# A change to a kernel

A Trainium2 kernel in raw Bass. Each change is traced through the code before it is run; then its result is given, and at the end why.

## The inputs

From the reference program:

~~~python
kernel_name = 'mk_rec_standalone_d1_rec_r8_5ce131'
_drawn_inputs = setup_inputs
def setup_inputs(seed: int=0):
    np.random.seed(seed)
    _w = jnp.asarray
    def _rec_inputs():
        import jax
        import jax.numpy as jnp
        _rk = jax.random.key(seed)
        r_inputs = -0.00171016 + 1.00035 * jax.random.normal(jax.random.fold_in(_rk, 1), (512, 40, 32), jnp.float32)
        return r_inputs
    r_inputs = _rec_inputs()
    def _L0_rec_setup():
        import jax, jax.numpy as jnp
        import numpy as np
        B, F0, K = (256, 40, 32)
        CIN_SIZE = [200, 200]
        def _cin(inputs, params):
            Bb, F0_, Kk = inputs.shape
            res = inputs
            outs = []
            for wq, wk, wv, cw in params:
                x0_wk = inputs * wk
                x0_wv = inputs * wv
                xi_wq = res * wq
                phi = jnp.einsum('bfk,bgk->bkfg', x0_wk, xi_wq)
                alpha = jax.nn.softmax(phi, axis=2)
                x = alpha * jnp.transpose(x0_wv, (0, 2, 1))[:, :, :, None]
                x = x.reshape(Bb, Kk, -1)
                out = jnp.einsum('bkc,cj->bjk', x, cw[0])
                outs.append(out)
                res = out
            cat = jnp.concatenate(outs, axis=1)
            return cat.sum(axis=-1)
        key = jax.random.key(seed)
        ks = jax.random.split(key, 1 + 4 * len(CIN_SIZE))
        field_num = [F0] + CIN_SIZE
        d = {'inputs': jax.random.normal(ks[0], (B, F0, K), dtype=jnp.float32)}
        for i in range(len(CIN_SIZE)):
            d[f'wq{i}'] = jax.random.normal(ks[1 + 4 * i], (1, field_num[i], K), dtype=jnp.float32) * 0.05
            d[f'wk{i}'] = jax.random.normal(ks[2 + 4 * i], (1, F0, K), dtype=jnp.float32) * 0.05
            d[f'wv{i}'] = jax.random.normal(ks[3 + 4 * i], (1, F0, K), dtype=jnp.float32) * 0.05
            lim = (6.0 / (F0 * field_num[i] + field_num[i + 1])) ** 0.5
            d[f'cw{i}'] = jax.random.uniform(ks[4 + 4 * i], (1, F0 * field_num[i], field_num[i + 1]), minval=-lim, maxval=lim, dtype=jnp.float32)
        return d
    _L0_rec_all = _L0_rec_setup()
    _L0_rec_in = {k: v for k, v in _L0_rec_all.items() if k in ('wq0', 'wk0', 'wv0', 'cw0', 'wq1', 'wk1', 'wv1', 'cw1')}
    del _L0_rec_all
    return {'r_inputs': r_inputs, 'L0_rec_wq0': _L0_rec_in['wq0'], 'L0_rec_wk0': _L0_rec_in['wk0'], 'L0_rec_wv0': _L0_rec_in['wv0'], 'L0_rec_cw0': _L0_rec_in['cw0'], 'L0_rec_wq1': _L0_rec_in['wq1'], 'L0_rec_wk1': _L0_rec_in['wk1'], 'L0_rec_wv1': _L0_rec_in['wv1'], 'L0_rec_cw1': _L0_rec_in['cw1']}
def setup_inputs(seed=0):
    import zlib
    import numpy as np
    out = dict(_drawn_inputs(seed))
    spreads = {}
    factors = {'L0_rec_wq0': 8.0, 'L0_rec_wk0': 8.0, 'L0_rec_wq1': 64.0, 'L0_rec_wk1': 64.0}
    for name, (base, spread) in spreads.items():
        noise = np.random.default_rng([zlib.crc32(name.encode()), seed]).standard_normal(out[name].shape)
        drawn = base * np.exp(spread * noise) if base else spread * noise
        out[name] = jnp.asarray(drawn.astype(out[name].dtype))
    for name, factor in factors.items():
        out[name] = (out[name] * factor).astype(out[name].dtype)
    return out
~~~

## The kernel

This version passes the check below. Parts that the changes do not touch are left out, as marked.

~~~python
import concourse.bass as bass
from concourse import mybir
from contextlib import ExitStack
B, F, K, J = 512, 40, 32, 200
G = J
P = 128
TILES = B * K // P
BT = P // K
KH = 16
U = P // KH
FA, FB = 5, 8
GU = 4
NA = 6
C0 = F * F
CH0 = 124
NCH0 = -(-C0 // CH0)
C1, CH1 = F * G, 125
NCH1 = C1 // CH1
# ... lines 19 to 26 stand in the diff
    with ExitStack() as ctx:
        def sb(name, shape, dt=f32):
            return ctx.enter_context(nc.sbuf_tensor(name, shape, dt))
        def pb(name, shape):
            return ctx.enter_context(nc.psum_tensor(name, shape, f32))
        def sem(name):
            return ctx.enter_context(nc.semaphore(name))
        a_parts = nc.dram_tensor("a_parts", (3, P, TILES * F), bf16, kind="Internal").ap()
        q_parts = nc.dram_tensor("q_parts", (2, 5, P, G), bf16, kind="Internal").ap()
        z_dram = nc.dram_tensor("z_dram", (B, F, G), f32, kind="Internal").ap()
        xt0 = sb("xt0", [P, F])
        xu = sb("xu", [P, 2, U * FA])
        w_sb = sb("w_sb", [P, 5, G])
        wvu = sb("wvu", [P, 2, FA])
        wv_mask = sb("wv_mask", [P, 2, FA, FB])
        fbm = sb("fbm", [P, FB])
        cw0_sb = sb("cw0_sb", [P, NCH0, J])
        big = sb("big", [P, NCH1, J])
        ident = sb("ident", [P, P])
        dga = sb("dga", [P, KH], bf16)
        ones_f = sb("ones_f", [P, 32])
        bck = sb("bck", [P, GU, P])
        ones_k = sb("ones_k", [P, 32])
        amx = sb("amx", [P, TILES])
        amn = sb("amn", [P, TILES])
        E = sb("E", [P, 4, FA, GU * G])
        a_rep = sb("a_rep", [NA * KH, 2, U * FA, FB], bf16)
        a_diag = sb("a_diag", [P, 2, U * FA, KH, FB], bf16)
        q_st = sb("q_st", [P, 2, U, G], bf16)
        q_out = sb("q_out", [P, 2, 5, G], bf16)
# ... lines 57 to 71 stand in the diff
        xr = E[:].rearrange("p s a g -> p (s a g)")[:, 0:NX]
        a_hi = bigf[:, NX:NX + NX // 2].bitcast(bf16)
        a_md = bigf[:, NX + NX // 2:2 * NX].bitcast(bf16)
        a_lo = bigf[:, 2 * NX:2 * NX + NX // 2].bitcast(bf16)
        psA = pb("psA", [P, 3, 512])
        psS = pb("psS", [P, 512])
        psB = pb("psB", [P, 512])
        psZ = pb("psZ", [P, 512])
        psM = pb("psM", [P, 2, 512])
        loaded = sem("loaded")
        loaded_x = sem("loaded_x")
        loaded_x0 = sem("loaded_x0")
        loaded_cw1 = sem("loaded_cw1")
        prep = sem("prep")
        a_split = sem("a_split")
        a_stored = sem("a_stored")
        mask_ready = sem("mask_ready")
        diag_zeroed = sem("diag_zeroed")
        a_loaded = sem("a_loaded")
        a_built = sem("a_built")
        v_built = sem("v_built")
        q_split = sem("q_split")
        q_stored = sem("q_stored")
        q_loaded = sem("q_loaded")
        arg_done = sem("arg_done")
        exp_done = sem("exp_done")
        sum_done = sem("sum_done")
        recip_done = sem("recip_done")
        spread_done = sem("spread_done")
        norm_done = sem("norm_done")
        z_done = sem("z_done")
        z_copied = sem("z_copied")
# ... lines 104 to 109 stand in the diff
        w0_done = sem("w0_done")
        y0_done = sem("y0_done")
        misc_done = sem("misc_done")
        misc_used = sem("misc_used")
        q_chain = sem("q_chain")
        q_read = sem("q_read")
        ks_stored = sem("ks_stored")
        z_loaded = [sem(f"z_loaded{n}") for n in range(2)]
        f_tr = sem("f_tr")
        f_cp = sem("f_cp")
        f_mm = sem("f_mm")
# ... lines 121 to 135 stand in the diff
            sp.dma_start(xr, x_rows).then_inc(loaded_x, 16)
            sp.dma_start(w_sb[:], w_rows).then_inc(loaded_x, 16)
            sp.dma_start(xt0[:], x_rows[:, 0:F]).then_inc(loaded_x0, 16)
            for dst, src in ((ident[:], ident_d), (dga[:], diag_a), (ones_f[:], sum_f), (bck[:], bcast_k), (ones_k[:], sum_k),
                             (fbm[:], fb_mask), (wvu[:], wv_units)):
                sp.dma_start(dst, src).then_inc(loaded, 16)
            sp.dma_start(cw0_sb[0:CH0, 0:NCH0 - 1, :], cw0[0:CH0 * (NCH0 - 1)].rearrange("(c p) j -> p c j", p=CH0)).then_inc(loaded, 16)
            sp.dma_start(cw0_sb[0:C0 - CH0 * (NCH0 - 1), NCH0 - 1, :], cw0[CH0 * (NCH0 - 1):C0]).then_inc(loaded, 16)
            sp.wait_ge(a_split, 3)
            for n, part in enumerate((a_hi, a_md, a_lo)):
# ... lines 146 to 160 stand in the diff
                sp.wait_ge(q_split, t + 1)
                sp.dma_start(q_parts[s].rearrange("n p g -> p n g"), q_out[:, s]).then_inc(q_stored, 16)
                sp.wait_ge(q_stored, (t + 1) * 16)
                for n, part in enumerate((0, 0, 0, 1, 1, 2, 3, 4)):
                    src = q_parts[s, part].rearrange("(u k) g -> k u g", k=KH)
                    sp.dma_start(q_st[n * KH:(n + 1) * KH, s], src).then_inc(q_loaded, 16)
# ... lines 167 to 190 stand in the diff
                for fa in range(FA):
# ... lines 192 to 202 stand in the diff
            for h in range(2):
                sp.wait_ge(z_stored[h], 16 * FA * TILES)
            zb = E[:].rearrange("p (n s) a g -> p n (s a g)", n=2)
            for n in range(B // P):
                if n > 1:
                    sp.wait_ge(f_tr, (n - 1) * NCH1 // 4)
                sp.dma_start(zb[:, n % 2], z_dram[n * P:(n + 1) * P].rearrange("b f g -> b (f g)")).then_inc(z_loaded[n % 2], 16)
            for n in range(B // P):
                sp.wait_ge(f_out, n + 1)
                sp.dma_start(out[n * P:(n + 1) * P, J:2 * J], w0[:, n * J:(n + 1) * J]).then_inc(out_stored, 16)
            sp.wait_ge(out_stored, 16 * (B // P))
        @block.tensor
        def _(pe):
            def arg_chunk(n, c, hs, s):
                fa, p = divmod(c, 2)
                bank = ARG_BANK[c]
                if not (isinstance(n, int) and n == 0 and c < 3):
                    pe.wait_ge(exp_done, n * CHUNKS + c - ARG_BACK[c] + 1)
                for j in range(2):
                    u = GU * hs + 2 * p + j
                    mm = nc.tensor.matmul(psA[:, bank, j * G:(j + 1) * G], a_diag[:, s, u * FA + fa].rearrange("p k b -> p (k b)"),
                                          q_st[:, s, u, :], start=True, stop=True)
                mm.then_inc(arg_done, 1)
            def group_ready(n, t, hs):
                if hs == 0:
                    pe.wait_ge(q_loaded, 16 * 8 * (t + 1))
                    pe.wait_ge(a_built, t + 1)
            def sums(i, e):
                pe.wait_ge(exp_done, (i + 1) * CHUNKS)
                pe.wait_ge(recip_done, i)
                for fa in range(FA):
                    for u in range(GU):
                        mm = nc.tensor.matmul(psS[32 * u:32 * u + 32, 0:G], ones_f[:], E[:, e, fa, u * G:(u + 1) * G],
                                              start=fa == 0, stop=fa == FA - 1)
                mm.then_inc(sum_done, 1)
            def spread(i, p):
                pe.wait_ge(recip_done, i + 1)
                pe.wait_ge(norm_done, 2 * i + p)
                for j in range(2):
                    mm = nc.tensor.matmul(psB[:, j * G:(j + 1) * G], bck[:, 2 * p + j, :], rS[:], start=True, stop=True)
                mm.then_inc(spread_done, 1)
            def ksum(i, b, h, s, e):
                pe.wait_ge(norm_done, 2 * i + b + 1)
                if b == 0:
                    pe.wait_ge(z_copied, i)
                for kh in range(2):
                    u = 2 * b + kh
                    for fa in range(FA):
                        q = min(fa, 3)
                        mm = nc.tensor.matmul(psZ[32 * q:32 * q + 32, b * G:(b + 1) * G], v_st[:, s, GU * h + u, fa, :],
                                              E[:, e, fa, u * G:(u + 1) * G],
                                              start=kh == 0 and fa < 4, stop=kh == 1 and fa != 3)
                if b == 1:
                    mm.then_inc(z_done, 1)
            def misc_free(T, j):
                if not (isinstance(T, int) and 6 * T + j < 2):
                    pe.wait_ge(misc_used, 6 * T + j - 1)
            def l0_transpose(T, j):
                if j == 0:
                    pe.wait_ge(y0_done, T + 1)
                misc_free(T, j)
                for c in range(4 * j, min(4 * j + 4, NCH0)):
                    n = min(CH0, C0 - c * CH0)
                    mm = nc.tensor.transpose(psM[0:n, j % 2, (c % 4) * P:(c % 4 + 1) * P], w0[:, c * CH0:c * CH0 + n], ident[:])
                mm.then_inc(misc_done, 1)
            def l0_product(T, c0, c1):
                if c0 == 0:
                    misc_free(T, 4)
                pe.wait_ge(misc_used, 6 * T + min((c1 - 1) // 4, 3) + 1)
                for c in range(c0, c1):
                    n = min(CH0, C0 - c * CH0)
                    mm = nc.tensor.matmul(psM[:, 0, 0:J], y0T[0:n, c, :], cw0_sb[0:n, c, :], start=c == 0, stop=c == NCH0 - 1)
                if c1 == NCH0:
                    mm.then_inc(misc_done, 1)
            def l0_ksum(T):
# ... lines 278 to 284 stand in the diff
                    prev = not (isinstance(i, int) and i == 0)
                    before = (1, 1 - s, 2 * (1 - s) + 1) if h == 0 else (0, s, 2 * s)
                    args = nxt or h == 0
                    nh, ns = 1 - h, s if h == 0 else 1 - s
                    def chunks(*cs):
                        if args:
                            for c in cs:
                                arg_chunk(i + 1, c, nh, ns)
                    if prev:
                        spread(i - 1, 0)
                    if args:
                        group_ready(i + 1, t + 1, nh)
                    chunks(0, 1)
                    sums(i, 2 * s + h)
                    if prev:
                        spread(i - 1, 1)
                    chunks(2, 3)
                    if sbk and h == 0:
                        l0_transpose(T, 0)
                        l0_transpose(T, 1)
                    if sbk and h == 1:
                        l0_product(T, 6, 9)
                    chunks(4, 5)
                    if prev:
                        ksum(i - 1, 0, *before)
                    if sbk and h == 0:
                        l0_transpose(T, 2)
                        l0_transpose(T, 3)
                    if sbk and h == 1:
                        l0_product(T, 9, NCH0)
                    chunks(6, 7)
                    if sbk and h == 0:
                        l0_product(T, 0, 3)
                    if sbk and h == 1:
                        l0_ksum(T)
                    if prev:
                        ksum(i - 1, 1, *before)
                    chunks(8, 9)
                    if sbk and h == 0:
                        l0_product(T, 3, 6)
            pe.wait_ge(loaded, 16 * N_CONST)
            for T in range(SB_LEAD):
                for j in range(4):
                    l0_transpose(T, j)
                l0_product(T, 0, NCH0)
                l0_ksum(T)
            group_ready(0, 0, 0)
            pe.wait_ge(diag_zeroed, 1)
# ... lines 333 to 344 stand in the diff
            spread(last, 1)
            ksum(last, 0, 1, (TILES - 1) % 2, last % 4)
            ksum(last, 1, 1, (TILES - 1) % 2, last % 4)
            zb = E[:].rearrange("p (n s) a g -> p n (s a g)", n=2)
            pe.wait_ge(loaded_cw1, 16)
            for n in range(B // P):
                pe.wait_ge(z_loaded[n % 2], 16 * (n // 2 + 1))
                def product(r):
                    pe.wait_ge(f_cp, n * NCH1 // 4 + r + 1)
                    for c in range(4 * r, 4 * r + 4):
                        mm = nc.tensor.matmul(psZ[:, 0:J], y0T[0:CH1, (c % 8), :], big[0:CH1, c, :], start=c == 0, stop=c == NCH1 - 1)
                    mm.then_inc(f_mm, 1)
                for r in range(NCH1 // 4):
                    m = n * NCH1 // 4 + r
                    if m >= 2:
                        pe.wait_ge(f_cp, m - 1)
                    for c in range(4 * r, 4 * r + 4):
                        mm = nc.tensor.transpose(psM[0:CH1, r % 2, (c % 4) * P:(c % 4 + 1) * P], zb[:, n % 2, c * CH1:(c + 1) * CH1], ident[:])
                    mm.then_inc(f_tr, 1)
                    if r == 0 and n:
                        pe.wait_ge(f_out, n)
                    if r:
                        product(r - 1)
                product(NCH1 // 4 - 1)
        @block.scalar
        def _(act):
            def exps(n, e, cs):
                for c in cs:
                    act.wait_ge(arg_done, n * CHUNKS + c + 1)
                    if c == 0 and not (isinstance(n, int) and n < 4):
# ... lines 375 to 383 stand in the diff
                    nc.scalar.copy(y0T[0:C0 - CH0 * 12, 12, :], psM[0:C0 - CH0 * 12, 1, 0:P]).then_inc(misc_used, 1)
                else:
                    nc.scalar.copy(y0T[0:CH0, 4 * j:4 * j + 4, :].rearrange("p c n -> p (c n)"), psM[0:CH0, j % 2, :]).then_inc(misc_used, 1)
            def out_copy(T):
                act.wait_ge(misc_done, 6 * T + 5)
                if not (isinstance(T, int) and T == 0):
                    act.wait_ge(q_read, T)
# ... lines 391 to 404 stand in the diff
                    args = nxt or h == 0
                    e = (2 * s + h + 1) % 4
                    def chunks(*cs):
                        if args:
                            exps(i + 1, e, cs)
                    chunks(0, 1, 2, 3)
# ... lines 411 to 418 stand in the diff
                        chunk_copy(T, 3)
                    if sbk and h == 1:
                        out_copy(T)
                    chunks(6, 7)
                    if sbk and h == 1:
                        ks_copy(T, s)
# ... lines 425 to 433 stand in the diff
                    ks_copy(T - 1, T - 1)
            exps(0, 0, range(CHUNKS))
            tiles_of(act, body)
            z_copy(2 * TILES - 1, 0, TILES - 1)
            for m in range(B // P * NCH1 // 4):
                act.wait_ge(f_tr, m + 1)
                if m >= 2:
                    act.wait_ge(f_mm, m - 1)
                nc.scalar.copy(y0T[0:CH1, 4 * (m % 2):4 * (m % 2) + 4, :].rearrange("p c n -> p (c n)"),
                               psM[0:CH1, m % 2, :]).then_inc(f_cp, 1)
        @block.gpsimd
        def _(pool):
            pool.wait_ge(loaded, 16 * N_CONST)
            nc.gpsimd.memset(v_st[:], 0.0).then_inc(mask_ready, 1)
            for kh in range(2):
                nc.gpsimd.tensor_tensor(wv_mask[:, kh], wvu[:, kh].unsqueeze(2).to_broadcast((P, FA, FB)),
                                        fbm[:].unsqueeze(1).to_broadcast((P, FA, FB)), ALU.mult).then_inc(mask_ready, 1)
            for s in range(2):
                pool.wait_ge(mask_ready, 3 + s)
                nc.gpsimd.tensor_copy(a_diag[NA * KH:P, s], dga[NA * KH:P].unsqueeze(1).unsqueeze(3).to_broadcast(
# ... lines 454 to 460 stand in the diff
                nc.gpsimd.tensor_tensor(a_diag[0:NA * KH, s],
# ... lines 462 to 467 stand in the diff
                vt = v_st[:, s].rearrange("p (b h) a c -> p h b a c", h=2)
                for kh in range(2):
                    for lo, hi, col in ((0, 4, 0), (4, 5, FB)):
                        last = nc.gpsimd.tensor_tensor(vt[:, kh, :, lo:hi, col:col + FB],
# ... lines 472 to 500 stand in the diff
            def w(n, width):
                return w_sb[:, n, 0:width]
            dve.wait_ge(loaded_x, 32)
            x3 = xr.rearrange("p (t f) -> p t f", f=F)
            a3 = a1.rearrange("p (t f) -> p t f", f=F)
            v = nc.vector
            v.tensor_tensor(a3, x3, w(3, F).unsqueeze(1).to_broadcast((P, TILES, F)), ALU.mult).then_inc(prep, 1)
            dve.wait_ge(prep, 1)
            v.tensor_reduce(amx[:], a3, AX.X, ALU.max).then_inc(prep, 1)
            v.tensor_reduce(amn[:], a3, AX.X, ALU.min).then_inc(prep, 1)
            v.tensor_copy(a_hi, a1).then_inc(a_split, 1)
            dve.wait_ge(a_split, 1)
            v.tensor_tensor(a1, a1, a_hi, ALU.subtract).then_inc(prep, 1)
            dve.wait_ge(prep, 4)
            v.tensor_copy(a_md, a1).then_inc(a_split, 1)
            dve.wait_ge(a_split, 2)
# ... lines 517 to 531 stand in the diff
                dve.wait_ge(ew_step, EW_STEPS * T + 5)
# ... lines 533 to 556 stand in the diff
                v.tensor_scalar(m, q, amx[:, bass.ds(T, 1)], None, ALU.mult).then_inc(q_chain, 1)
                v.tensor_copy(q_out[:, s, 0, :], q).then_inc(q_chain, 1)
                dve.wait_ge(q_chain, at + 3)
                v.scalar_tensor_tensor(out=m, in0=q, scalar=amn[:, bass.ds(T, 1)], in1=m, op0=ALU.mult, op1=ALU.max).then_inc(q_chain, 1)
                v.tensor_tensor(r, q, q_out[:, s, 0, :], ALU.subtract).then_inc(q_chain, 1)
                dve.wait_ge(q_chain, at + 5)
# ... lines 563 to 572 stand in the diff
                dve.sem_inc(q_read, 1)
            def recip(i):
                dve.wait_ge(sum_done, i + 1)
                dve.wait_ge(spread_done, 2 * i)
                v.reciprocal(rS[:], psS[:, 0:G]).then_inc(recip_done, 1)
            def normalise(i, p, e):
# ... lines 579 to 609 stand in the diff
                normalise(2 * TILES - 1, p, (2 * TILES - 1) % 4)
            for n in range(B // P):
                dve.wait_ge(f_mm, (n + 1) * NCH1 // 4)
                v.tensor_copy(w0[:, n * J:(n + 1) * J], psZ[:, 0:J]).then_inc(f_out, 1)
def kernel(r_inputs, L0_rec_wq0, L0_rec_wk0, L0_rec_wv0, L0_rec_cw0, L0_rec_wq1, L0_rec_wk1, L0_rec_wv1, L0_rec_cw1):
    import numpy as np
    import ml_dtypes
    import concourse.bacc as bacc
    from concourse.bass_utils import run_bass_kernel_spmd
    x = np.asarray(r_inputs)
    c = np.ascontiguousarray
    rows = x.transpose(0, 2, 1).reshape(TILES, P, F)
    x_rows = c(rows.transpose(1, 0, 2).reshape(P, TILES * F))
    x_units = c(x.reshape(TILES, BT, FA, FB, 2, KH).transpose(5, 3, 0, 1, 4, 2).reshape(P, TILES * U * FA))
    w_rows = np.zeros((P, 5, G), np.float32)
    for n, wt in enumerate((L0_rec_wq0, L0_rec_wk0, L0_rec_wv0, L0_rec_wk1, L0_rec_wq1)):
        wt = np.asarray(wt)[0].T
        w_rows[:, n, :wt.shape[1]] = np.tile(wt, (BT, 1))
    wv_units = c(np.asarray(L0_rec_wv1)[0].reshape(FA, FB, 2, KH).transpose(3, 1, 2, 0).reshape(P, 2, FA))
    p = np.arange(P)
    ident = np.eye(P, dtype=np.float32)
    diag_a = (p[:, None] % KH == np.arange(KH)).astype(np.float32)
    diag_a[NA * KH:] *= -1
    sum_f = (p[:, None] // FB == np.arange(32) % KH).astype(np.float32)
    bcast_k = np.zeros((P, GU, P), np.float32)
    for u in range(GU):
        bcast_k[32 * u + p // FB, u, p] = 1
    sum_k = (p[:, None] // K == np.arange(32)).astype(np.float32)
    fb_mask = (p[:, None] % FB == np.arange(FB)).astype(np.float32)
    arrays = {
        "x_rows": x_rows, "x_units": x_units, "w_rows": w_rows, "wv_units": wv_units,
        "cw0": c(np.asarray(L0_rec_cw0)[0]), "cw1": c(np.asarray(L0_rec_cw1)[0]),
        "ident_d": ident, "diag_a": diag_a.astype(ml_dtypes.bfloat16), "sum_f": sum_f, "bcast_k": bcast_k,
        "sum_k": sum_k, "fb_mask": fb_mask,
    }
    nc = bacc.Bacc("TRN2", target_bir_lowering=False, num_devices=1)
    args = {n: nc.dram_tensor(n, a.shape, mybir.dt.from_np(a.dtype), kind="ExternalInput").ap() for n, a in arrays.items()}
    out = nc.dram_tensor("out", (B, 2 * J), mybir.dt.float32, kind="ExternalOutput").ap()
    cin_kernel(nc, *args_in_order(args), out)
# ... lines 649 to 653 left out
~~~

## The check

Each version is built for the chip and then run in the instruction-level simulator with its race detector on. The run must end, and the outputs must be finite and agree with the reference within bounds. A version can fail by a data race, a semaphore race, a deadlock, NaN or inf, wrong values, a read of memory that it has not written, or a refusal by the build. The simulator fills memory that was never written with NaN and refuses most reads of bytes that still belong to an earlier tile.

## Change 1, to the kernel above

~~~diff
--- before.py
+++ after.py
@@ -19,8 +19,8 @@
 CHUNKS = FA * 2
 ARG_BANK = [0, 1, 2, 0, 1, 2, 0, 1, 2, 1]
 ARG_BACK = [4, 2, 4, 3, 3, 3, 3, 3, 3, 2]
-EW_LEAD, SB_LEAD = 3, 2
-EW_STEPS, Q_STEPS = 8, 11
+A_LEAD, EW_LEAD, SB_LEAD = 4, 3, 2
+EW_STEPS, Q_STEPS = 7, 11
 def cin_kernel(nc, x_rows, x_units, w_rows, wv_units, cw0, cw1, ident_d, diag_a, sum_f, bcast_k, sum_k, fb_mask, out):
     f32, bf16 = mybir.dt.float32, mybir.dt.bfloat16
     ALU, ACT, AX = mybir.AluOpType, mybir.ActivationFunctionType, mybir.AxisListType
@@ -57,15 +57,14 @@
         v_st = sb("v_st", [P, 2, U, FA, 32])
         rS = sb("rS", [P, G])
         zS = sb("zS", [P, 2, 2 * G])
-        ks = sb("ks", [BT, 2, J])
-        s0 = sb("s0", [P, 10, F])
+        ks = sb("ks", [BT, J])
+        s0 = sb("s0", [P, 2, 6, F])
         s0m = sb("s0m", [P, 2])
-        arg0 = sb("arg0", [P, C0])
+        arg0 = sb("arg0", [P, 2, C0])
         w0 = sb("w0", [P, C0])
         y0T = sb("y0T", [P, NCH0, P])
         o0 = sb("o0", [P, J])
-        qf = sb("qf", [P, 4, G])
-        a0, q0, v0, m0, t0, sum0, rec0 = (s0[:, n, :] for n in range(7))
+        qf = sb("qf", [P, 3, G])
         bigf = big[:].rearrange("p c j -> p (c j)")
         NX = TILES * F
         a1 = bigf[:, 0:NX]
@@ -104,6 +103,7 @@
         z_stored = [sem(f"z_stored{h}") for h in range(2)]
         ew_step = sem("ew_step")
         prod0 = sem("prod0")
+        sum0_done = sem("sum0_done")
         arg0_done = sem("arg0_done")
         exp0_done = sem("exp0_done")
         recip0_done = sem("recip0_done")
@@ -121,15 +121,15 @@
         f_out = sem("f_out")
         out_stored = sem("out_stored")
         block = ctx.enter_context(nc.Block())
-        NLOOP = (TILES - 4) // 2
+        NLOOP = (TILES - 6) // 2
         def tiles_of(engine, body):
             for t in range(2):
-                body(t, t, True, True, True, True)
+                body(t, t, True, True, True, True, True)
             with engine.Fori(1, NLOOP) as pair:
                 for s in range(2):
-                    body(pair * 2 + s, s, True, True, True, True)
+                    body(pair * 2 + s, s, True, True, True, True, True)
             for t in range(2 * NLOOP, TILES):
-                body(t, t % 2, t + EW_LEAD < TILES, t + SB_LEAD < TILES, t + 1 < TILES, t + EW_LEAD + 1 < TILES)
+                body(t, t % 2, t + A_LEAD < TILES, t + EW_LEAD < TILES, t + SB_LEAD < TILES, t + 2 < TILES, t + 1 < TILES)
         N_CONST = 9
         @block.sync
         def _(sp):
@@ -146,15 +146,11 @@
                 sp.dma_start(a_parts[n], part).then_inc(a_stored, 16)
             sp.wait_ge(a_stored, 48)
             sp.dma_start(big[0:CH1], cw1.rearrange("(c p) j -> p c j", p=CH1)).then_inc(loaded_cw1, 16)
-            def load_a(t, s, used=None):
+            def load_a(t, s, t_now=None):
                 sp.dma_start(xu[:, s], x_units[:, bass.ds(t * U * FA, U * FA)]).then_inc(a_loaded, 16)
                 for n, part in enumerate((0, 1, 2, 0, 1, 0)):
-                    if n == 1 and used is not None:
-                        sp.wait_ge(arg_done, used)
-                    if n == 2 and used is not None:
-                        sp.wait_ge(q_loaded, 128 * t)
-                    if n == 3 and used is not None:
-                        sp.wait_ge(ks_stored, 16 * (t - 1 + SB_LEAD))
+                    if n == 3 and t_now is not None:
+                        sp.wait_ge(ks_stored, 16 * (t_now + 1))
                     src = a_parts[part, :, bass.ds(t * F, F)].rearrange("(u k) f -> k u f", k=KH)
                     sp.dma_start(a_rep[n * KH:(n + 1) * KH, s].rearrange("p (u a) b -> p u (a b)", u=U), src).then_inc(a_loaded, 16)
             def move_q(t, s):
@@ -167,24 +163,35 @@
             def load_x0(T):
                 sp.dma_start(xt0[:], x_rows[:, bass.ds(T * F, F)]).then_inc(loaded_x0, 16)
             load_a(0, 0)
-            for T in range(1, EW_LEAD + 1):
+            for T in range(1, A_LEAD + 1):
+                if T == A_LEAD:
+                    for n in range(SB_LEAD):
+                        sp.wait_ge(misc_used, 6 * (n + 1))
+                        sp.dma_start(out[n * BT:(n + 1) * BT, 0:J], ks[:]).then_inc(ks_stored, 16)
+                        if n == 0:
+                            move_q(0, 0)
+                            sp.wait_ge(ks_stored, 16)
                 sp.wait_ge(ew_step, EW_STEPS * (T - 1) + 3)
                 load_x0(T)
-            move_q(0, 0)
-            def body(t, s, ew, sbk, nxt, more_x):
+            sp.wait_ge(a_built, 1)
+            load_a(1, 1)
+            def body(t, s, eA, eB, sbk, nx2, nxt):
                 if nxt:
-                    sp.wait_ge(v_built, t)
-                    load_a(t + 1, 1 - s, 2 * CHUNKS * t)
                     move_q(t + 1, 1 - s)
+                if not (isinstance(t, int) and t == 0):
+                    store_z(2 * t - 1, 0)
+                if eA and not (isinstance(t, int) and t + A_LEAD + 1 >= TILES):
+                    sp.wait_ge(ew_step, EW_STEPS * (t + A_LEAD) + 3)
+                    load_x0(t + A_LEAD + 1)
+                if nx2:
+                    sp.wait_ge(a_built, t + 2)
+                    load_a(t + 2, s, t)
+                store_z(2 * t, 1)
                 if sbk:
+                    if not nx2:
+                        sp.wait_ge(ks_stored, 16 * (t + 1))
                     sp.wait_ge(misc_used, 6 * (t + SB_LEAD + 1))
-                    sp.dma_start(out[bass.ds((t + SB_LEAD) * BT, BT), 0:J], ks[:, s]).then_inc(ks_stored, 16)
-                if more_x:
-                    sp.wait_ge(ew_step, EW_STEPS * (t + EW_LEAD) + 3)
-                    load_x0(t + EW_LEAD + 1)
-                for h in range(2):
-                    if not (isinstance(t, int) and 2 * t + h < 1):
-                        store_z(2 * t + h - 1, h)
+                    sp.dma_start(out[bass.ds((t + SB_LEAD) * BT, BT), 0:J], ks[:]).then_inc(ks_stored, 16)
             def store_z(i, h):
                 sp.wait_ge(z_copied, i + 1)
                 zd = z_dram[bass.ds(2 * i, 2)]
@@ -192,11 +199,6 @@
                     row = 32 * fa if fa < 4 else 96 + FB
                     sp.dma_start(zd[:, fa * FB:(fa + 1) * FB, :].rearrange("b f g -> f b g"),
                                  zS[row:row + FB, h].rearrange("f (b g) -> f b g", b=2)).then_inc(z_stored[h], 16)
-            for t in range(SB_LEAD):
-                sp.wait_ge(misc_used, 6 * (t + 1))
-                if t:
-                    sp.wait_ge(ks_stored, 16 * t)
-                sp.dma_start(out[t * BT:(t + 1) * BT, 0:J], ks[:, t % 2]).then_inc(ks_stored, 16)
             tiles_of(sp, body)
             store_z(2 * TILES - 1, 0)
             sp.wait_ge(ks_stored, 16 * TILES)
@@ -278,7 +280,7 @@
                 misc_free(T, 5)
                 pe.wait_ge(misc_used, 6 * T + 5)
                 nc.tensor.matmul(psM[0:32, 1, 0:J], ones_k[:], o0[:], start=True, stop=True).then_inc(misc_done, 1)
-            def body(t, s, ew, sbk, nxt, more_x):
+            def body(t, s, eA, eB, sbk, nx2, nxt):
                 T = t + SB_LEAD
                 for h in range(2):
                     i = 2 * t + h
@@ -333,12 +335,12 @@
             pe.wait_ge(v_built, 1)
             for c in range(CHUNKS):
                 arg_chunk(0, c, 0, 0)
-            def body_v(t, s, ew, sbk, nxt, more_x):
+            def body_v(t, s, eA, eB, sbk, nx2, nxt):
                 if nxt:
                     pe.wait_ge(v_built, t + 1)
                 else:
                     pe.wait_ge(v_built, TILES)
-                body(t, s, ew, sbk, nxt, more_x)
+                body(t, s, eA, eB, sbk, nx2, nxt)
             tiles_of(pe, body_v)
             last = 2 * TILES - 1
             spread(last, 0)
@@ -375,9 +377,9 @@
                         act.wait_ge(z_done, n - 3)
                     nc.scalar.activation(E[:, e, c // 2, (c % 2) * 2 * G:(c % 2 + 1) * 2 * G], psA[:, ARG_BANK[c], 0:2 * G],
                                          ACT.Exp).then_inc(exp_done, 1)
-            def exp0(T):
+            def exp0(T, s):
                 act.wait_ge(arg0_done, T + 1)
-                nc.scalar.activation(arg0[:], arg0[:], ACT.Exp).then_inc(exp0_done, 1)
+                nc.scalar.activation(arg0[:, s], arg0[:, s], ACT.Exp).then_inc(exp0_done, 1)
             def chunk_copy(T, j):
                 act.wait_ge(misc_done, 6 * T + j + 1)
                 if j == 3:
@@ -391,14 +393,13 @@
                 nc.scalar.copy(o0[:], psM[:, 0, 0:J]).then_inc(misc_used, 1)
             def ks_copy(T, s):
                 act.wait_ge(misc_done, 6 * T + 6)
-                if not (isinstance(T, int) and T < 2):
-                    act.wait_ge(ks_stored, 16 * (T - 1))
-                nc.scalar.copy(ks[:, s], psM[0:BT, 1, 0:J]).then_inc(misc_used, 1)
+                act.wait_ge(ks_stored, 16 * T)
+                nc.scalar.copy(ks[:], psM[0:BT, 1, 0:J]).then_inc(misc_used, 1)
             def z_copy(i, h, n):
                 act.wait_ge(z_done, i + 1)
                 act.wait_ge(z_stored[h], 16 * FA * n)
                 nc.scalar.copy(zS[:, h], psZ[:, 0:2 * G]).then_inc(z_copied, 1)
-            def body(t, s, ew, sbk, nxt, more_x):
+            def body(t, s, eA, eB, sbk, nx2, nxt):
                 T = t + SB_LEAD
                 for h in range(2):
                     i = 2 * t + h
@@ -411,8 +412,6 @@
                     if sbk and h == 0:
                         chunk_copy(T, 0)
                         chunk_copy(T, 1)
-                    if ew and h == 1:
-                        exp0(t + EW_LEAD)
                     chunks(4, 5)
                     if sbk and h == 0:
                         chunk_copy(T, 2)
@@ -425,9 +424,11 @@
                     chunks(8, 9)
                     if not (isinstance(i, int) and i == 0):
                         z_copy(i - 1, h, t if h else t - 1)
-            for T in range(EW_LEAD):
-                exp0(T)
-                if T:
+                    if eA and h == 1:
+                        exp0(t + A_LEAD, s)
+            for T in range(A_LEAD):
+                exp0(T, T % 2)
+                if 1 <= T <= SB_LEAD:
                     for j in range(4):
                         chunk_copy(T - 1, j)
                     out_copy(T - 1)
@@ -454,7 +455,7 @@
                     (2 * KH, U * FA, KH, FB))).then_inc(mask_ready, 1)
             pool.wait_ge(mask_ready, 5)
             nc.gpsimd.sem_inc(diag_zeroed, 1)
-            def build(t, s):
+            def build_a(t, s):
                 pool.wait_ge(a_loaded, 16 * (NA + 1) * (t + 1))
                 if not (isinstance(t, int) and t < 2):
                     pool.wait_ge(arg_done, 2 * CHUNKS * (t - 1))
@@ -462,6 +463,8 @@
                                         a_rep[:, s].unsqueeze(2).to_broadcast((NA * KH, U * FA, KH, FB)),
                                         dga[0:NA * KH].unsqueeze(1).unsqueeze(3).to_broadcast((NA * KH, U * FA, KH, FB)),
                                         ALU.mult).then_inc(a_built, 1)
+            def build_v(t, s):
+                pool.wait_ge(a_loaded, 16 * (NA + 1) * (t + 1))
                 if not (isinstance(t, int) and t < 2):
                     pool.wait_ge(z_done, 2 * (t - 1))
                 xt = xu[:, s].rearrange("p (b h a) -> p h b a", h=2, a=FA)
@@ -472,29 +475,34 @@
                                                        xt[:, kh, :, lo:hi].unsqueeze(3).to_broadcast((P, U // 2, hi - lo, FB)),
                                                        wv_mask[:, kh, lo:hi].unsqueeze(1).to_broadcast((P, U // 2, hi - lo, FB)), ALU.mult)
                 last.then_inc(v_built, 1)
-            def product0(T):
+            def product0(T, s):
                 pool.wait_ge(ew_step, EW_STEPS * T + 3)
-                if not (isinstance(T, int) and T == 0):
-                    pool.wait_ge(y0_done, T)
-                nc.gpsimd.tensor_tensor(arg0[:].rearrange("p (f g) -> p f g", f=F), a0.unsqueeze(2).to_broadcast((P, F, F)),
-                                        q0.unsqueeze(1).to_broadcast((P, F, F)), ALU.mult).then_inc(prod0, 1)
-            def weights0(T):
+                if not (isinstance(T, int) and T < 2):
+                    pool.wait_ge(y0_done, T - 1)
+                nc.gpsimd.tensor_tensor(arg0[:, s].rearrange("p (f g) -> p f g", f=F), s0[:, s, 0].unsqueeze(2).to_broadcast((P, F, F)),
+                                        s0[:, s, 1].unsqueeze(1).to_broadcast((P, F, F)), ALU.mult).then_inc(prod0, 1)
+            def weights0(T, s):
                 pool.wait_ge(recip0_done, T + 1)
                 if not (isinstance(T, int) and T == 0):
                     pool.wait_ge(misc_done, 6 * T - 2)
-                nc.gpsimd.tensor_tensor(w0[:].rearrange("p (f g) -> p f g", f=F), v0.unsqueeze(2).to_broadcast((P, F, F)),
-                                        rec0.unsqueeze(1).to_broadcast((P, F, F)), ALU.mult).then_inc(w0_done, 1)
-            for T in range(EW_LEAD):
-                product0(T)
-                weights0(T)
-            build(0, 0)
-            def body(t, s, ew, sbk, nxt, more_x):
-                if ew:
-                    product0(t + EW_LEAD)
+                nc.gpsimd.tensor_tensor(w0[:].rearrange("p (f g) -> p f g", f=F), s0[:, s, 2].unsqueeze(2).to_broadcast((P, F, F)),
+                                        s0[:, s, 5].unsqueeze(1).to_broadcast((P, F, F)), ALU.mult).then_inc(w0_done, 1)
+            for T in range(A_LEAD):
+                product0(T, T % 2)
+                if T < EW_LEAD:
+                    weights0(T, T % 2)
+            build_v(0, 0)
+            build_a(0, 0)
+            build_a(1, 1)
+            def body(t, s, eA, eB, sbk, nx2, nxt):
+                if eB:
+                    weights0(t + EW_LEAD, 1 - s)
+                if eA:
+                    product0(t + A_LEAD, s)
                 if nxt:
-                    build(t + 1, 1 - s)
-                if ew:
-                    weights0(t + EW_LEAD)
+                    build_v(t + 1, 1 - s)
+                if nx2:
+                    build_a(t + 2, s)
             tiles_of(pool, body)
         @block.vector
         def _(dve):
@@ -517,15 +525,12 @@
             v.tensor_tensor(a1, a1, a_md, ALU.subtract).then_inc(prep, 1)
             dve.wait_ge(prep, 5)
             v.tensor_copy(a_lo, a1).then_inc(a_split, 1)
-            def ew_small(T):
-                if not (isinstance(T, int) and T == 0):
-                    dve.wait_ge(y0_done, T)
-                    dve.wait_ge(w0_done, T)
+            def ew_small(T, s):
+                a0, q0, v0, m0, t0 = (s0[:, s, n] for n in range(5))
                 dve.wait_ge(loaded_x0, 16 * (T + 1))
-                x = xt0[:]
-                v.tensor_tensor(a0, x, w(1, F), ALU.mult).then_inc(ew_step, 1)
-                v.tensor_tensor(q0, x, w(0, F), ALU.mult).then_inc(ew_step, 1)
-                v.tensor_tensor(v0, x, w(2, F), ALU.mult).then_inc(ew_step, 1)
+                v.tensor_tensor(a0, xt0[:], w(1, F), ALU.mult).then_inc(ew_step, 1)
+                v.tensor_tensor(q0, xt0[:], w(0, F), ALU.mult).then_inc(ew_step, 1)
+                v.tensor_tensor(v0, xt0[:], w(2, F), ALU.mult).then_inc(ew_step, 1)
                 dve.wait_ge(ew_step, EW_STEPS * T + 3)
                 v.tensor_reduce(s0m[:, 0:1], a0, AX.X, ALU.max).then_inc(ew_step, 1)
                 v.tensor_reduce(s0m[:, 1:2], a0, AX.X, ALU.min).then_inc(ew_step, 1)
@@ -533,24 +538,24 @@
                 v.tensor_scalar(t0, q0, s0m[:, 0:1], None, ALU.mult).then_inc(ew_step, 1)
                 dve.wait_ge(ew_step, EW_STEPS * T + 6)
                 v.scalar_tensor_tensor(out=m0, in0=q0, scalar=s0m[:, 1:2], in1=t0, op0=ALU.mult, op1=ALU.max).then_inc(ew_step, 1)
-            def ew_shift(T):
+            def ew_shift(T, s):
                 dve.wait_ge(ew_step, EW_STEPS * T + 7)
                 dve.wait_ge(prod0, T + 1)
-                p3 = arg0[:].rearrange("p (f g) -> p f g", f=F)
-                v.tensor_tensor(p3, p3, m0.unsqueeze(1).to_broadcast((P, F, F)), ALU.subtract).then_inc(arg0_done, 1)
-            def ew_sum(T):
+                p3 = arg0[:, s].rearrange("p (f g) -> p f g", f=F)
+                v.tensor_tensor(p3, p3, s0[:, s, 3].unsqueeze(1).to_broadcast((P, F, F)), ALU.subtract).then_inc(arg0_done, 1)
+            def ew_sum(T, s):
                 dve.wait_ge(exp0_done, T + 1)
-                v.tensor_reduce(sum0, arg0[:].rearrange("p (f g) -> p g f", f=F), AX.X, ALU.add).then_inc(ew_step, 1)
-                dve.wait_ge(ew_step, EW_STEPS * T + 8)
-                v.reciprocal(rec0, sum0).then_inc(recip0_done, 1)
-            def ew_apply(T):
+                v.tensor_reduce(s0[:, s, 4], arg0[:, s].rearrange("p (f g) -> p g f", f=F), AX.X, ALU.add).then_inc(sum0_done, 1)
+                dve.wait_ge(sum0_done, T + 1)
+                v.reciprocal(s0[:, s, 5], s0[:, s, 4]).then_inc(recip0_done, 1)
+            def ew_apply(T, s):
                 dve.wait_ge(w0_done, T + 1)
-                v.tensor_tensor(w0[:], arg0[:], w0[:], ALU.mult).then_inc(y0_done, 1)
+                v.tensor_tensor(w0[:], arg0[:, s], w0[:], ALU.mult).then_inc(y0_done, 1)
             def q_parts_of(T, s):
                 dve.wait_ge(misc_used, 6 * T + 6)
                 if not (isinstance(T, int) and T < 2):
                     dve.wait_ge(q_stored, 16 * (T - 1))
-                q, m, r, r2 = (qf[:, n, :] for n in range(4))
+                q, m, r = (qf[:, n, :] for n in range(3))
                 at = Q_STEPS * T
                 v.tensor_tensor(q, o0[:], w(4, G), ALU.mult).then_inc(q_chain, 1)
                 dve.wait_ge(q_chain, at + 1)
@@ -563,10 +568,10 @@
                 v.tensor_copy(q_out[:, s, 3, :], m).then_inc(q_chain, 1)
                 v.tensor_copy(q_out[:, s, 1, :], r).then_inc(q_chain, 1)
                 dve.wait_ge(q_chain, at + 7)
-                v.tensor_tensor(r2, m, q_out[:, s, 3, :], ALU.subtract).then_inc(q_chain, 1)
+                v.tensor_tensor(m, m, q_out[:, s, 3, :], ALU.subtract).then_inc(q_chain, 1)
                 v.tensor_tensor(r, r, q_out[:, s, 1, :], ALU.subtract).then_inc(q_chain, 1)
                 dve.wait_ge(q_chain, at + 9)
-                v.tensor_copy(q_out[:, s, 4, :], r2).then_inc(q_chain, 1)
+                v.tensor_copy(q_out[:, s, 4, :], m).then_inc(q_chain, 1)
                 v.tensor_copy(q_out[:, s, 2, :], r).then_inc(q_chain, 1)
                 dve.wait_ge(q_chain, at + 11)
                 dve.sem_inc(q_split, 1)
@@ -579,31 +584,35 @@
                 dve.wait_ge(spread_done, 2 * i + p + 1)
                 x = E[:, e, :, p * 2 * G:(p + 1) * 2 * G]
                 v.tensor_tensor(x, x, psB[:, 0:2 * G].unsqueeze(1).to_broadcast((P, FA, 2 * G)), ALU.mult).then_inc(norm_done, 1)
-            def body(t, s, ew, sbk, nxt, more_x):
-                X, Q = t + EW_LEAD, t + SB_LEAD
+            def body(t, s, eA, eB, sbk, nx2, nxt):
+                A, X, Q = t + A_LEAD, t + EW_LEAD, t + SB_LEAD
                 i = 2 * t
-                if not (isinstance(t, int) and t == 0):
+                prev = not (isinstance(t, int) and t == 0)
+                if prev:
                     normalise(i - 1, 0, 2 * (1 - s) + 1)
+                if eB:
+                    ew_sum(X, 1 - s)
+                if eA:
+                    ew_small(A, s)
+                if prev:
                     normalise(i - 1, 1, 2 * (1 - s) + 1)
                 recip(i)
-                if ew:
-                    ew_small(X)
-                    ew_shift(X)
                 normalise(i, 0, 2 * s)
+                if eB:
+                    ew_apply(X, 1 - s)
                 normalise(i, 1, 2 * s)
                 recip(i + 1)
-                if ew:
-                    ew_sum(X)
+                if eA:
+                    ew_shift(A, s)
                 if sbk:
                     q_parts_of(Q, s)
-                if ew:
-                    ew_apply(X)
-            for T in range(EW_LEAD):
-                ew_small(T)
-                ew_shift(T)
-                ew_sum(T)
-                ew_apply(T)
-                if T:
+            for T in range(A_LEAD):
+                ew_small(T, T % 2)
+                ew_shift(T, T % 2)
+                if T < EW_LEAD:
+                    ew_sum(T, T % 2)
+                    ew_apply(T, T % 2)
+                if 1 <= T <= SB_LEAD:
                     q_parts_of(T - 1, T - 1)
             tiles_of(dve, body)
             for p in range(2):
~~~

### Trace

1. Hunks in order.
- Constants: adds `A_LEAD=4`; `EW_STEPS` goes 8 to 7.
- Buffers: `ks` single, `s0` [2,6,F], `arg0` doubled, `qf` three rows.
- Semaphore `sum0_done` is new.
- `tiles_of`: `NLOOP=(TILES-6)//2`, new flags eA, eB, sbk, nx2, nxt.
- SP: `load_a` loses its `arg_done` and `q_loaded` waits; the preamble stores `ks` and runs `move_q(0, 0)`; the body is reordered and `load_a` runs two tiles ahead.
- PE: signatures only.
- ACT: `exp0(T, s)` moves to the end of the body; single-slot `ks_copy`.
- Pool: `build` splits into `build_a` and `build_v`; `product0` and `weights0` take slots.
- DVE: ew stages on slots; `m` is reused for `r2`; body reordered.

2. Space. Bytes per partition:
- `xt0` to `fbm`: 160+320+4000+40+320+32 = 4872.
- `cw0_sb` 10400 and `big` 51200: 66472.
- `ident` to `ones_k`, 2848: 69320. `amx`/`amn` 1024: 70344.
- `E` 64000: 134344. `a_rep` 1280, `a_diag` 20480, `q_st` 6400, `q_out` 4000: 166504.
- `v_st` 10240, `rS` 800, `zS` 3200, `ks` 800: 181544.
- `s0` 1920, `s0m` 8, `arg0` 12800, `w0` 6400, `y0T` 6656, `o0` 800, `qf` 2400: 212528.

The Trainium skill's SBUF page gives about 208 KiB usable. The margin is about 300 bytes; rounding `wvu` and `s0m` up to 32-byte multiples costs 48. It fits.

3. Loop bounds. TILES=128, so NLOOP=61 and the loop covers tiles 2 to 121. At t=121 the furthest index is `load_x0(126)`. At t=122 `load_x0(127)` runs; at t=123 the guard `t + A_LEAD + 1 >= TILES` stops 128. sbk (t<=125) implies nx2 (t<=125), so the `if not nx2` wait is idle. All indices stay in bounds.

4. Does `ew_small(T)` overwrite slot s while tile T-2 is still read? `product0(T-2)` is covered by DVE's `dve.wait_ge(prod0, T-1)` in `ew_shift(T-2)`, and `weights0(T-2)` by `w0_done` in `ew_apply(T-2)`. In body t, T=t+4, and `ew_apply(t+2)` ran in body t-1; for t=0 it ran in the preamble at T=2. Row 4 serves as both `t0` and the sum; the sum follows the wait on `EW_STEPS * T + 7`, when `m0` has read `t0`. The steps count 3+2+1+1=7, matching the constant. `s0m` is safe because the reduces of T+1 follow a wait for 7(T+1)+3, beyond step 7 of T.

5. `arg0[:, s]`: `product0(T)` waits `y0_done >= T-1`, which means `ew_apply(T-2)` has finished. `w0`: `weights0(T)` waits `misc_done 6T-2`, the fourth transpose of T-1, and those transposes waited on `y0_done`. Both are closed. In `q_parts_of`, the in-place `m` update follows `at + 7`, after `q_out[3]` was copied from it.

6. Can the preamble hang? SP at T=4 waits `misc_used 6`, stores, runs `move_q(0,0)` (q_split 1 comes from `q_parts_of(0)` at DVE T=1), waits `ks_stored 16`, then `misc_used 12`. ACT's `ks_copy(1)` needs `ks_stored 16`, already issued. `ew_small(3)` needs `load_x0(3)`, issued before this branch. Pool `product0(3)` needs ew_step 24, supplied by `ew_small(3)`; then `build_v(0)` and `build_a(0)` give SP its `a_built 1`. No cycle.

7. Steady body t. DVE `ew_apply(t+3)` needs `weights0(t+3)`, which needs PE's transposes of t+2 in h=0; these need `y0_done t+3` from body t-1 and `norm_done` from `normalise(i-1,0)`, issued earlier. Pool `build_v(t+1)` needs z_done 2t, produced in PE h=0. ACT `exp0(t+4)` needs `ew_shift(t+4)`, after `recip(2t+1)`, whose sums are in h=1. Each producer comes earlier, so no hang is found.

8. `load_a(t+2, s)` overwrites `a_rep[:, s]` and `xu[:, s]` of tile t. It waits `a_built t+2`, i.e. `build_a(t+1)`, which Pool issues after `build_v(t)` and `build_a(t)`. Each core works in order, so all cores finishing the later one have finished the earlier ones. `a_loaded` increments of t+2 follow Pool's wait for t+1's full count. Closed.

9. Waits removed from `load_a`: `sp.wait_ge(arg_done, used)` and `sp.wait_ge(q_loaded, 128 * t)`, both formerly ahead of `move_q`. What protects `q_st[:, 1-s]` in the middle? Before `move_q(t+1)` in body t, SP finished `store_z(2t-2, 1)`, waiting `z_copied >= 2t-1`. ACT made that copy after `ksum(2t-2)`, which PE issues in i=2t-1, after group 2t-1's chunks and after `group_ready(2t, t, 0)`. So tile t-1's reads are over, and PE's wait `q_loaded >= 128(t+1)` is already met. Memory and counting are both closed for t>=1; at t=1, `z_copied 1` does it.

10. At t=0 there is no earlier `store_z`. The preamble's `move_q(0, 0)` issues eight DMAs on `q_loaded`, and body 0's `move_q(1, 1)` issues eight more on the same semaphore. PE's `group_ready(0, 0, 0)` waits `q_loaded >= 128`. What separates the batches? Between them SP waits on `ks_stored 16`, `misc_used 12`, `ew_step 24`, `a_built 1`, `q_split 2` and `q_stored 32`.

None depends on `q_loaded`: `q_split 2` comes from `q_parts_of(1)`, which needs `misc_used 12`; `a_built 1` comes from `build_a(0, 0)`, which needs `a_loaded`, constants and Pool's earlier preamble instructions, `product0(3)` with its ew_step 24 among them; `q_stored` counts only the `q_parts` writes. PE reaches its `q_loaded` wait after `l0_ksum(1)`, and nothing SP waits for comes from after it. The old `load_a(1, 1, 0)` had `wait_ge(q_loaded, 128 * 1)` at n=2; that line is gone.

11. Does issue order from SP save it? The Trainium skill's DMA page says completion is not FIFO per issuing engine, and that in-flight DMAs sharing one semaphore can fill each other's count. So 128 can be reached with increments of tile 1 while a tile 0 part of `q_st[:, 0]` is still landing. The batches write different `q_st` and `q_parts` slots, so the first fault is the count itself. The kernel elsewhere separates such cases with `z_loaded[n % 2]` and `z_stored[h]`.

12. Remaining: `ks` writes are serialised by `ks_stored 16T`, and `loaded_x0` by the ew_step waits. Weighing: space, slots and progress close. The open item is the `q_loaded` count at tile 0, unordered on every schedule though benign if tile 0's DMAs happen to finish early. The forecast is that the race detector reports a semaphore race on `q_loaded` at the start.

Verdict before the run: it fails with a semaphore race (chance of passing: 20 in 100).

### Result

The version passed the check.

## Why change 1 passed

A near version deadlocked:

~~~text
DeadlockException: Deadlock detected!
simulate(): machine quiescent with 29 timeline(s) still parked — deadlock:
  core 0 I-3533: parked on SemWait { wait: SyncWait { sync_type: semaphore, id: 128, ant_name: Some("arg0_done"), wait_mode: sem_ge_imm, wait_value: Some(2), wait_reg: None }, receive_overhead_ns: 8 }
  core 0 I-4539: parked on SemWait { wait: SyncWait { sync_type: semaphore, id: 125, ant_name: Some("ew_step"), wait_mode: sem_ge_imm, wait_value: Some(10), wait_reg: None }, receive_overhead_ns: 35 }
[cut]
~~~

From that version to this one:

~~~diff
--- before.py
+++ after.py
@@ -164,10 +164,16 @@
                 sp.dma_start(xt0[:], x_rows[:, bass.ds(T * F, F)]).then_inc(loaded_x0, 16)
             load_a(0, 0)
+            for T in range(1, A_LEAD + 1):
+                if T == A_LEAD:
+                    for n in range(SB_LEAD):
+                        sp.wait_ge(misc_used, 6 * (n + 1))
+                        sp.dma_start(out[n * BT:(n + 1) * BT, 0:J], ks[:]).then_inc(ks_stored, 16)
+                        if n == 0:
+                            move_q(0, 0)
+                            sp.wait_ge(ks_stored, 16)
+                sp.wait_ge(ew_step, EW_STEPS * (T - 1) + 3)
+                load_x0(T)
             sp.wait_ge(a_built, 1)
             load_a(1, 1)
-            for T in range(1, A_LEAD + 1):
-                sp.wait_ge(ew_step, EW_STEPS * (T - 1) + 3)
-                load_x0(T)
-            move_q(0, 0)
             def body(t, s, eA, eB, sbk, nx2, nxt):
                 if nxt:
@@ -194,9 +200,4 @@
                     sp.dma_start(zd[:, fa * FB:(fa + 1) * FB, :].rearrange("b f g -> f b g"),
                                  zS[row:row + FB, h].rearrange("f (b g) -> f b g", b=2)).then_inc(z_stored[h], 16)
-            for t in range(SB_LEAD):
-                sp.wait_ge(misc_used, 6 * (t + 1))
-                if t:
-                    sp.wait_ge(ks_stored, 16 * t)
-                sp.dma_start(out[t * BT:(t + 1) * BT, 0:J], ks[:]).then_inc(ks_stored, 16)
             tiles_of(sp, body)
             store_z(2 * TILES - 1, 0)
~~~

The riskiest place is SP's preamble order. The message decides the case and the code supplies the chain.

In the near version `sp.wait_ge(a_built, 1)` stood before the `load_x0` loop. `a_built` comes from `build_a(0, 0)`, which Pool issues after `product0(T, T % 2)` for T=0 to 3. `product0(1)` waits `ew_step` 7+3=10. Those steps need `ew_small(1)`, which waits `loaded_x0` 32, hence `load_x0(1)`, which SP had not issued. I-4539, on `ew_step` 10, is likely `product0(1)`; I-3533, on `arg0_done` 2, is likely `exp0(1)`, starved by the same cycle.

This version runs the loop first, so `a_built` depends on nothing SP still holds.

Moving the loop alone would leave a second cycle (not run). `load_x0(4)` waits `ew_step` 24, from `ew_small(3)`, which follows `q_parts_of(1, 1)` and its `misc_used` 12. That count needs `ks_copy(1)`, which waits `ks_stored` 16. The near version issued that store after the loop; now it stands inside, before the wait for 24.

The `q_loaded` batches of tiles 0 and 1 are separated on the chip by `sp.wait_ge(q_stored, (t + 1) * 16)`, as explained below. Which ordering the checker used is not printed.

The trace in hindsight. Steps 10 and 11 went wrong. Step 10 dismissed `q_stored 32` because it "counts only the `q_parts` writes".

`move_q(1, 1)` issues the `q_parts` store after tile 0's eight loads, on the same SP row. The store spans 128 partitions and each load 16, so by the Trainium skill's rule for k all use 16 SDMA engines. That page also says a semaphore increment lands only after every earlier write from its SDMA engine. Reaching 32 therefore means tile 0's loads and increments have landed before tile 1's loads are issued.

Step 11 cited the warning about non-FIFO completion without checking k; the page's example is a k = 1 DMA after a k = 16 one. Step 12's "unordered on every schedule" falls with it. No run shows a `q_loaded` fault, and the passing version does not have one by this rule.

Step 6 traced the preamble correctly, and the space and loop counts hold on recount.

To carry over. When preamble loads move, follow each wait of the issuing engine through its producer's earlier instructions back to that engine. Before calling two DMA batches on one semaphore unordered, check whether an intervening awaited DMA uses the same queue and all the same SDMA engines.
